# A change to a kernel

A Trainium2 kernel in raw Bass. Each change is traced through the code before it is run; then its result is given, and at the end why.

## The inputs

From the reference program:

~~~python
kernel_name = 'mk_conv_attn_hybrid_d2_conv_nchw256_r2_dcbaa4'
~~~

The reference program's inputs, by name, type and shape:

~~~text
x: float32 [4, 128, 32, 32]
L0_conv_Wq: float32 [16, 128]
L0_conv_bq: float32 [16]
L0_conv_Wk: float32 [16, 128]
L0_conv_bk: float32 [16]
L0_conv_Wv: float32 [128, 128]
L0_conv_bv: float32 [128]
L0_conv_gamma: float32 [1]
L1_attn_qkv_w: float32 [128, 2048]
L1_attn_qkv_b: float32 [2048]
L1_attn_lunchbox: float32 [128, 32]
L1_attn_proj_w: float32 [1024, 128]
L1_attn_proj_b: float32 [128]
L1_ffn_router_w: float32 [8, 128]
L1_ffn_w1: float32 [8, 341, 128]
L1_ffn_w2: float32 [8, 128, 341]
L1_ffn_w3: float32 [8, 341, 128]
~~~

## The kernel

This version passes the check below. Parts that the changes do not touch are left out, as marked.

~~~python
from contextlib import ExitStack
import concourse.bass as bass
from concourse import mybir
ALU = mybir.AluOpType
ACT = mybir.ActivationFunctionType
AX_X = mybir.AxisListType.X
F32 = mybir.dt.float32
F32R = mybir.dt.float32r
BF16 = mybir.dt.bfloat16
I32 = mybir.dt.int32
P = 128
C_IDENT = 0
C_LOW = 128
C_RANK = 129
C_BASE = 137
C_TILE = 145
FFN_MAX = 72
C_ROW = C_TILE + FFN_MAX
C_DIGIT = C_ROW + 1
C_IOTA = C_DIGIT + FFN_MAX
C_HIGH = C_IOTA + P
C_COLS = C_HIGH + 16
class Uses:
    def __init__(self, filled, drained, total, **first):
        self.filled, self.drained, self.total, self.first = filled, drained, total, first
    def before(self, i, use, n=0):
        return i * self.total + (self.first[use] + n + 1)
    def after(self, i, use, n=0):
        return i * self.total + (self.first[use] + n + 2)
    def full(self, i, use, n=0):
        return i * self.total + (self.first[use] + n + 1)
def conv_attn_moe_kernel(nc, x, cst, tri, tokid, pad_ids, wqk, bqk, wvT, bvB, gammaB, wq, bq, lunch, wvD, bvD, wp, bpB,
                         routerT, w13, w2T, out):
    IMAGES, C, N = x.shape
    TILES = N // P
    TOKENS = IMAGES * N
    DQK = 16
    STACK = 4 * DQK
    HEADS = wp.shape[1]
    EXPERTS = routerT.shape[1]
    HID2 = w13.shape[2]
    HID = HID2 // 2
    CHUNK = -(-HID // 3)
    REGION = TOKENS
    FFN_TILES = 2 * TOKENS // P + EXPERTS
    assert FFN_TILES == FFN_MAX
    RESULTS = 2 * TOKENS + 2 * EXPERTS * P
    HALVES = 2 * IMAGES
    SLOTS8 = 8
    GROUPS = FFN_TILES // SLOTS8
    assert GROUPS % 2 == 1
    AHEAD = 6
    H13 = 170
    W_A = HID2 // 2 + 1
    SLOTS = pad_ids.shape[0] * pad_ids.shape[1]
    HALF = N // 2
    VCOLS = C + 1
    ids_dram = nc.dram_tensor("ids_dram", [SLOTS, 1], I32, kind="Internal").ap()
    ln2_dram = nc.dram_tensor("ln2_dram", [TOKENS, C], F32, kind="Internal").ap()
    y_dram = nc.dram_tensor("y_dram", [RESULTS, C], F32, kind="Internal").ap()
    with ExitStack() as ctx:
        def sb(name, shape, dt=F32):
            return ctx.enter_context(nc.sbuf_tensor(name + "_sb", shape, dt))
        def psum(name, shape):
            return ctx.enter_context(nc.psum_tensor(name, shape, F32))
        def sem(name):
            return ctx.enter_context(nc.semaphore(name))
# ... lines 68 to 80 left out
        bpB_s = sb("bpB_s", [P, C])
# ... lines 82 to 101 left out
        t1 = sb("t1", [P, TILES, C])
# ... lines 103 to 107 left out
        ln1 = sb("ln1", [P, TILES, C])
        lnT = sb("lnT", [P, N])
        lnT_hi = sb("lnT_hi", [P, N], F32R)
        lnT_lo = sb("lnT_lo", [P, N], F32R)
# ... lines 112 to 163 left out
        def place(cols):
            used[0] += cols
            assert used[0] <= TILES * N
            return spare[:, used[0] - cols:used[0]]
# ... lines 168 to 184 left out
        K = TILES // 2
        A = [Uses(sem("a_filled0"), sem("a_drained0"), 6 + TILES, qk=0, xt=1, v=2, scores=3, rows=3 + TILES, ln2=4 + TILES, route=5 + TILES),
             Uses(sem("a_filled1"), sem("a_drained1"), 5 + TILES, qk=0, xt=1, v=2, scores=3, rows=3 + TILES, ln2=4 + TILES)]
        S = [Uses(sem("s_filled0"), sem("s_drained0"), K + 1 + HEADS // 2, scores=0, rank=K, weff=K + 1),
             Uses(sem("s_filled1"), sem("s_drained1"), K + HEADS // 2, scores=0, weff=K)]
        Cb = [Uses(sem("c_filled0"), sem("c_drained0"), K + 3, pv=0, ln1=K, qsum=K + 1, attn=K + 2),
              Uses(sem("c_filled1"), sem("c_drained1"), K + 2, pv=0, ln1=K, attn=K + 1)]
        def routed(bank, i, use):
            past = isinstance(i, int) and i == IMAGES - 1
            first = bank.first["ln2" if "ln2" in bank.first else "rank"]
            return i + 1, use, -first if past else 0
# ... lines 196 to 199 left out
        STACK_STEPS, MAX_STEPS, NORM_STEPS, GATE_STEPS = 3, 4, 24, 23
        LN1_STEP, SECOND_STEP, BOTH_STEP, SLOT_STEP = 8, 6, 11, 15
        LN2_STEP = (20, 24)
        G_STEP = (13, 16)
        setup, den_ready, tok_step, bias_added = sem("setup"), sem("den_ready"), sem("tok_step"), sem("bias_added")
        heads_made, weff_high, lnT_split = sem("heads_made"), sem("weff_high"), sem("lnT_split")
        MAX_BESIDE = [[0], [1], [2], [3], [4], [5], [6], [7]]
# ... lines 207 to 220 left out
        def experts_loop(eng, tile, begin=lambda group, groups: None):
            def body(first, groups):
                for j in range(groups * SLOTS8):
                    tile(first + j, j % SLOTS8, j)
            begin(0, 1)
            body(0, 1)
            for g in range((GROUPS - 3) // 2):
                begin(g * 2 + 1, 2)
                body(g * (2 * SLOTS8) + SLOTS8, 2)
            begin(GROUPS - 2, 2)
            body((GROUPS - 2) * SLOTS8, 2)
        def wait_apart(eng, s, value):
            eng.wait_ge(s, value)
            eng.sem_inc(waits_passed, 1)
        def at_least(eng, s, value):
            if not isinstance(value, int) or value > 0:
                eng.wait_ge(s, value)
        def gathered_value(t, k):
            return (t - k) * (16 // SLOTS8) + 16
# ... lines 240 to 257 left out
            def store_ln2(i):
                sp.wait_ge(norm_step, i * NORM_STEPS + NORM_STEPS)
                sp.dma_start(ln2_dram[bass.ds(i * N, N), :].rearrange("(n p) c -> p n c", p=P), ln2[:]).then_inc(ln2_stored, 16)
            def load_x(i):
                sp.wait_ge(A[1].filled, A[1].full(i - 1, "v"))
                sp.dma_start(xc[:], x[bass.ds(i, 1)].rearrange("i c n -> c (i n)")).then_inc(x_loaded, 16)
# ... lines 264 to 288 left out
        def _(pe):
            def mm(bank, lhsT, rhs, start=True, stop=True):
                return nc.tensor.matmul(bank, lhsT, rhs, start=start, stop=stop)
            def project_qk(i):
                pe.wait_ge(x_loaded, i * 16 + 16)
                for h in range(2):
                    pe.wait_ge(A[h].drained, A[h].before(i, "qk"))
                    mm(bank_a[h][:, :], wqk_s[:], xc[:, h * HALF:(h + 1) * HALF]).then_inc(A[h].filled, 1)
            def project_xt(i):
                for h in range(2):
                    pe.wait_ge(A[h].drained, A[h].before(i, "xt"))
                    for j in range(4):
                        n = 4 * h + j
                        last = nc.tensor.transpose(bank_a[h][:, j * C:(j + 1) * C], xc[:, n * P:(n + 1) * P], ident)
                    last.then_inc(A[h].filled, 1)
            def project_v(i):
                for h in range(2):
                    pe.wait_ge(A[h].drained, A[h].before(i, "v"))
                    for j in range(4):
                        n = 4 * h + j
                        last = mm(bank_a[h][:, j * C:(j + 1) * C], xc[:, n * P:(n + 1) * P], wvT_s[:])
                    last.then_inc(A[h].filled, 1)
            def scores_by_query(i, n):
                if n == 0:
                    pe.wait_ge(stack_step, i * STACK_STEPS + (STACK_STEPS + 1))
                for h in range(2):
                    pe.wait_ge(A[h].drained, A[h].before(i, "scores", n))
                    mm(bank_a[h][:, :], q_stack[0:STACK, n * P:(n + 1) * P],
                       k_stack[0:STACK, h * HALF:(h + 1) * HALF]).then_inc(A[h].filled, 1)
            def max_rows(i):
                pe.wait_ge(max_step, i * MAX_STEPS + MAX_STEPS)
                for h in range(2):
                    pe.wait_ge(A[h].drained, A[h].before(i, "rows"))
                    for j in range(4):
                        last = nc.tensor.transpose(bank_a[h][0:STACK + 2, j * P:(j + 1) * P], max_cols[:, 4 * h + j, :], ident)
                    last.then_inc(A[h].filled, 1)
            def scores_by_key(i, m):
                if m == 0:
                    for h in range(2):
                        pe.wait_ge(A[h].drained, A[h].after(i, "rows"))
                s = S[m % 2]
                pe.wait_ge(s.drained, s.before(i, "scores", m // 2))
                for h in range(2):
                    last = mm(bank_s[m % 2][:, h * HALF:(h + 1) * HALF], k_stack[:, m * P:(m + 1) * P],
                              q_stack[:, h * HALF:(h + 1) * HALF])
                last.then_inc(s.filled, 1)
            def weigh_values(i, n):
                if n == 0:
                    for s in S:
                        pe.wait_ge(s.drained, s.after(i, "scores", TILES // 2 - 1))
                c = Cb[n % 2]
                pe.wait_ge(c.drained, c.before(i, "pv", n // 2))
                for m in range(TILES):
                    last = mm(bank_c[n % 2][:, 0:VCOLS], probs[:, m, n * P:(n + 1) * P], v_ext[:, m, :],
                              start=(m == 0), stop=(m == TILES - 1))
                last.then_inc(c.filled, 1)
            def turn_half(bank, src, h):
                for j in range(4):
                    last = nc.tensor.transpose(bank[:, j * C:(j + 1) * C], src[:, 4 * h + j, :], ident)
                return last
            def turn_ln1(i, h):
                pe.wait_ge(norm_step, i * NORM_STEPS + LN1_STEP // 2 * (h + 1))
                pe.wait_ge(Cb[h].drained, Cb[h].before(i, "ln1"))
                turn_half(bank_c[h], ln1, h).then_inc(Cb[h].filled, 1)
            def head_sums(i):
                for h in range(2):
                    pe.wait_ge(Cb[h].drained, Cb[h].after(i, "ln1"))
                for hd in range(HEADS):
                    last = mm(bank_c[0][:, 2 * hd:2 * hd + 2], wq_s[:, hd * P:(hd + 1) * P], ln1_sum[:, :])
                last.then_inc(Cb[0].filled, 1)
            def head_weight(i, hd):
                pe.wait_ge(norm_step, i * NORM_STEPS + G_STEP[hd // 4])
                s = S[hd % 2]
                pe.wait_ge(s.drained, s.before(i, "weff", hd // 2))
                for h in range(2):
                    for n, (g, w) in enumerate(((g_wv_hi, wp_hi), (g_wv_hi, wp_lo), (g_wv_lo, wp_hi))):
                        last = mm(bank_s[hd % 2][:, h * HALF:(h + 1) * HALF], g[:, hd, :],
                                  w[:, 4 * h:4 * h + 4, :].rearrange("p k c -> p (k c)"), start=(n == 0), stop=(n == 2))
                last.then_inc(s.filled, 1)
            def biases(i):
                for h in range(2):
                    pe.wait_ge(Cb[h].drained, Cb[h].before(i, "attn"))
                    for hd in range(4):
                        mm(bank_c[h][:, hd * C:(hd + 1) * C], g_bv[:, 4 * h + hd:4 * h + hd + 1].broadcast_to([P, P]),
                           wp_sum[:], start=(hd == 0), stop=False)
            def linear_attention(i, h, k):
                if k == 0:
                    pe.wait_ge(lnT_split, 2 * i + 2)
                    for s in S:
                        pe.wait_ge(s.drained, s.after(i, "weff", 2 * h + 1))
                for n, (t, w) in enumerate(((lnT_hi, weff_hi), (lnT_hi, weff_lo), (lnT_lo, weff_hi))):
                    last = mm(bank_c[h][:, :], t[:, k:N:HEADS], w[:, k, 4 * h:4 * h + 4, :].rearrange("p h c -> p (h c)"),
                              start=False, stop=(k == HEADS - 1 and n == 2))
                if k == HEADS - 1:
                    last.then_inc(Cb[h].filled, 1)
            def turn_ln2(i, h):
                pe.wait_ge(norm_step, i * NORM_STEPS + LN2_STEP[h])
                pe.wait_ge(A[h].drained, A[h].before(*routed(A[h], i, "ln2")))
                turn_half(bank_a[h], ln2, h).then_inc(A[h].filled, 1)
            def route(i, h):
                if h == 0:
                    pe.wait_ge(A[0].drained, A[0].before(*routed(A[0], i, "route")))
                pe.wait_ge(A[h].drained, A[h].after(*routed(A[h], i, "ln2")))
                for n in range(4 * h, 4 * h + 4):
                    last = mm(bank_a[0][:, n * EXPERTS:(n + 1) * EXPERTS], lnT[:, n * P:(n + 1) * P], routerT_s[:])
                if h == 1:
                    last.then_inc(A[0].filled, 1)
            def rank(i):
                pe.wait_ge(gate_step, i * GATE_STEPS + BOTH_STEP)
                pe.wait_ge(S[0].drained, S[0].before(*routed(S[0], i, "rank")))
                W = TILES * EXPERTS
                flat = both[:].rearrange("p n e -> p (n e)")
                mm(bank_s[0][:, 0:W], tri_s[:, 0:P], flat, stop=False)
                for n in range(1, TILES):
                    mm(bank_s[0][:, n * EXPERTS:W], tri_s[:, P:2 * P], flat[:, 0:W - n * EXPERTS], start=False, stop=False)
                for n in range(TILES):
                    last = mm(bank_s[0][:, W:W + EXPERTS], tri_s[:, P:2 * P], both[:, n, :], start=False, stop=(n == TILES - 1))
                last.then_inc(S[0].filled, 1)
            def pass_routing():
                for bank, uses in ((A[0], 2), (A[1], 1), (S[0], 1)):
                    pe.wait_ge(bank.drained, bank.before(0, "rank" if bank is S[0] else "ln2"))
                    pe.sem_inc(bank.filled, uses)
                    pe.sem_inc(bank.drained, uses)
            def image(i, first=False, last=False):
                for n in range(TILES):
                    weigh_values(i, n)
                    if first and n == 0:
                        pass_routing()
                    if not first and n == 3:
                        for h in range(2):
                            turn_ln2(i - 1, h)
                    if not first and n == 4:
                        for h in range(2):
                            route(i - 1, h)
                if not last:
                    project_qk(i + 1)
                    project_xt(i + 1)
                if first:
                    pe.wait_ge(loaded["attn"], 16 * 7)
                    pe.wait_ge(heads_made, 5)
                turn_ln1(i, 0)
                if not first:
                    rank(i - 1)
                turn_ln1(i, 1)
                head_sums(i)
                if not last:
                    project_v(i + 1)
                for hd in range(HEADS):
                    head_weight(i, hd)
                    if not last:
                        for n in MAX_BESIDE[hd]:
                            scores_by_query(i + 1, n)
                    if hd == 3:
                        biases(i)
                    if hd >= 4:
                        for k in (2 * (hd - 4), 2 * (hd - 4) + 1):
                            linear_attention(i, 0, k)
                if not last:
                    max_rows(i + 1)
                for k in range(HEADS):
                    linear_attention(i, 1, k)
                    if not last:
                        scores_by_key(i + 1, k)
# ... lines 452 to 472 left out
            def turn_x(t, k):
                at_least(pe, x_lo_ready, t - 1)
                pe.wait_ge(gathered[k], gathered_value(t, k))
                nc.tensor.transpose(bank_a[k % 2][:, 0:P], x_rows[k], ident).then_inc(x_turned, 1)
            def hidden13(t, k, e):
                pe.wait_ge(x_lo_ready, t + 1)
                at_least(pe, hidden_ready, t - 1)
                hi, lo = x_hi[k % 2], x_lo[k % 2]
                for h, cols in enumerate((slice(0, W_A), slice(W_A, HID2))):
                    dst = bank_s[k % 2][:, H13 + cols.start:H13 + cols.stop]
                    for n, (x_part, w_part) in enumerate(((hi, w13_hi), (hi, w13_lo), (lo, w13_hi))):
                        last = mm(dst, x_part[:], w_part.rearrange("p (e h) -> p e h", h=HID2)[:, bass.ds(e, 1), cols].rearrange("p a h -> p (a h)"), start=(n == 0), stop=(n == 2))
                last.then_inc(h13_ready, 1)
            def turn_hidden(t, k):
                pe.wait_ge(hidden_ready, t + 1)
                at_least(pe, hiddenT_ready, t)
                for c in range(3):
                    last = nc.tensor.transpose(bank_c[0][0:CHUNK, c * P:(c + 1) * P], hidden[k % 2][:, c * CHUNK:(c + 1) * CHUNK], ident)
                last.then_inc(hidden_turned, 1)
            def result(t, k, e):
                pe.wait_ge(hiddenT_ready, t + 1)
                at_least(pe, y_kept, t)
                for c in range(3):
                    rows = min(CHUNK, HID - c * CHUNK)
                    last = mm(bank_c[1][:, 0:C], hiddenT[k % 2][0:rows, c, :],
                              w2_s[c][0:rows, bass.ds(e, 1), :].rearrange("p a c -> p (a c)"), start=(c == 0), stop=(c == 2))
                last.then_inc(y_ready, 1)
            def tile(t, k, j):
                hidden13(t, k, experts[j + 2])
                if not isinstance(t, int) or t + 2 < FFN_TILES:
                    turn_x(t + 2, (k + 2) % SLOTS8)
                if not isinstance(t, int) or t >= 1:
                    turn_hidden(t - 1, (k - 1) % SLOTS8)
                if not isinstance(t, int) or t >= 2:
                    result(t - 2, (k - 2) % SLOTS8, experts[j])
            experts = []
            def load_experts(group, groups):
                bits = (EXPERTS - 1).bit_length()
                numbers = nc.values_load_multi_w_load_instructions(table[0:1, bass.ds(group, groups)], engines=[mybir.EngineType.PE],
                                                                   min_val=0, max_val=EXPERTS ** (SLOTS8 + 2) - 1)[1]
                experts[:] = [(number >> (bits * j)) & (EXPERTS - 1) for n, number in enumerate(numbers)
                              for j in range(2 if n else 0, SLOTS8 + 2)]
# ... lines 515 to 540 left out
        def _(act):
            def stack_sums(i):
                for h in range(2):
                    act.wait_ge(A[h].filled, A[h].full(i, "qk"))
                    act.wait_ge(stack_step, i * STACK_STEPS + 1)
                    nc.scalar.activation(qk_sum[:, h * HALF:(h + 1) * HALF], bank_a[h][:, :], ACT.Identity,
                                         bias=vec_s[:, 0:1]).then_inc(A[h].drained, 1)
            def keep_xt(i):
                for h in range(2):
                    if not isinstance(i, int) or i > 0:
                        act.wait_ge(Cb[h].drained, Cb[h].after(i - 1, "pv", K - 1))
                    act.wait_ge(A[h].filled, A[h].full(i, "xt"))
                    nc.scalar.copy(xt[:, 4 * h:4 * h + 4, :], bank_a[h][:, :].rearrange("p (n c) -> p n c", c=C)).then_inc(A[h].drained, 1)
            def max_rows(i):
                for h in range(2):
                    act.wait_ge(A[h].filled, A[h].full(i, "rows"))
                    nc.scalar.copy(q_stack[STACK:STACK + 2, h * HALF:(h + 1) * HALF],
                                   bank_a[h][STACK:STACK + 2, :]).then_inc(A[h].drained, 1)
            def exps(i, m):
                s = S[m % 2]
                act.wait_ge(s.filled, s.full(i, "scores", m // 2))
                nc.scalar.activation(probs[:, m, :], bank_s[m % 2][:, :], ACT.Exp, scale=DQK ** -0.5).then_inc(s.drained, 1)
            def split_w13(part):
                act.wait_ge(w13_loaded, 16)
                for c in Cb:
                    act.wait_ge(c.filled, c.full(IMAGES - 1, "attn"))
                nc.scalar.copy(w13_hi[:, part], w13_raw[:, part]).then_inc(w13_parts, 1)
            def keep_ln1T(i):
                for h in range(2):
                    act.wait_ge(Cb[h].filled, Cb[h].full(i, "ln1"))
                    nc.scalar.activation(lnT[:, h * HALF:(h + 1) * HALF], bank_c[h][:, :], ACT.Identity,
                                         accum_out=ln1_sum[:, h:h + 1]).then_inc(Cb[h].drained, 1)
            def keep_weff(i):
                for hd in range(HEADS):
                    s = S[hd % 2]
                    act.wait_ge(s.filled, s.full(i, "weff", hd // 2))
                    nc.scalar.copy(weff_hi[:, :, hd, :], bank_s[hd % 2][:, :].rearrange("p (k c) -> p k c", c=C)).then_inc(weff_high, 1)
            def keep_ln2T(i, h):
                act.wait_ge(A[h].filled, A[h].full(*routed(A[h], i, "ln2")))
                nc.scalar.copy(lnT[:, h * HALF:(h + 1) * HALF], bank_a[h][:, :]).then_inc(A[h].drained, 1)
            def gate_exps(i):
                act.wait_ge(gate_step, i * GATE_STEPS + SECOND_STEP)
                nc.scalar.activation(prob[:].rearrange("p n e -> p (n e)"), logit[:].rearrange("p n e -> p (n e)"), ACT.Exp)
                nc.scalar.activation(second[:], lesser[:], ACT.Exp).then_inc(exp_ready, 1)
            def image(i, first=False, last=False):
                if not first:
                    for h in range(2):
                        keep_ln2T(i - 1, h)
                    gate_exps(i - 1)
                if not last:
                    stack_sums(i + 1)
                    keep_xt(i + 1)
                keep_ln1T(i)
                keep_weff(i)
                if not last:
                    max_rows(i + 1)
                    for m in range(TILES):
                        exps(i + 1, m)
# ... lines 599 to 612 left out
            def silu(t, k):
                act.wait_ge(h13_ready, t + 1)
                at_least(act, hidden_ready, t - 1)
                nc.scalar.activation(silu1[k % 2], bank_s[k % 2][:, H13:H13 + HID], ACT.Silu).then_inc(silu_ready, 1)
            def high_part(t, k):
                act.wait_ge(x_turned, t + 1)
                at_least(act, h13_ready, t - 1)
                nc.scalar.copy(x_hi[k % 2][:], bank_a[k % 2][:, 0:P]).then_inc(x_hi_ready, 1)
            def keep_y(t, k):
                act.wait_ge(y_ready, t + 1)
                if not isinstance(t, int) or t >= SLOTS8:
                    act.wait_ge(scattered[k], scattered_value(t, k) - 16)
                nc.scalar.copy(y_rows[k], bank_c[1][:, 0:C]).then_inc(y_kept, 1)
            def tile(t, k, j):
                silu(t, k)
                if not isinstance(t, int) or t + 2 < FFN_TILES:
                    high_part(t + 2, (k + 2) % SLOTS8)
                if not isinstance(t, int) or t >= 2:
                    keep_y(t - 2, (k - 2) % SLOTS8)
# ... lines 632 to 636 left out
            for h in range(HALVES):
                act.wait_ge(y_loaded[h], 32)
                for j in range(4):
                    last = nc.scalar.activation(y_in[:, h, 1, j, :], y_in[:, h, 1, j, :], ACT.Copy, scale=gates[:, 1, 4 * h + j:4 * h + j + 1])
                last.then_inc(y_scaled, 1)
        @block.vector
        def _(dve):
            V = nc.vector
            def step(ins, s, start, n):
                ins.then_inc(s, 1)
                dve.wait_ge(s, start + n)
            def bcast_e(ap):
                return ap.unsqueeze(2).broadcast_to([P, TILES, EXPERTS])
            def make_stacks(i):
                s0 = i * STACK_STEPS + 1
                for h in range(2):
                    dve.wait_ge(A[h].drained, A[h].after(i, "qk"))
                step(V.tensor_copy(qk_hi[:], qk_sum[:]), stack_step, s0, 1)
                for k, (dst, lo) in enumerate(((q_stack, 0), (k_stack, STACK))):
                    rows = slice(lo, lo + STACK)
                    V.scalar_tensor_tensor(out=dst[0:STACK, :], in0=qk_hi[rows, :].bitcast(F32), scalar=cst_s[rows, C_LOW:C_LOW + 1],
                                           in1=qk_sum[rows, :], op0=ALU.mult, op1=ALU.add).then_inc(stack_step, 1)
            def keep_v(i):
                for h in range(2):
                    dve.wait_ge(A[h].filled, A[h].full(i, "v"))
                    V.scalar_tensor_tensor(out=v_ext[:, 4 * h:4 * h + 4, 0:C], in0=bank_a[h][:, :].rearrange("p (n c) -> p n c", c=C),
                                           scalar=vec_s[:, 1:2], in1=gbv[:].unsqueeze(1).broadcast_to([P, 4, C]),
                                           op0=ALU.mult, op1=ALU.add).then_inc(A[h].drained, 1)
            def row_max(i, n):
                for h in range(2):
                    dve.wait_ge(A[h].filled, A[h].full(i, "scores", n))
                    V.reduce_max(row_max2[:, n, h:h + 1], bank_a[h][:, :], AX_X).then_inc(A[h].drained, 1)
            def negate_max(i):
                s0 = i * MAX_STEPS
                for h in range(2):
                    dve.wait_ge(A[h].drained, A[h].after(i, "scores", TILES - 1))
                step(V.tensor_reduce(neg_max[:], row_max2[:], AX_X, ALU.max, negate=True), max_step, s0, 1)
                step(V.tensor_copy(neg_max_hi[:], neg_max[:]), max_step, s0, 2)
                V.tensor_copy(max_cols[:, :, STACK], neg_max_hi[:].bitcast(F32)).then_inc(max_step, 1)
                V.tensor_tensor(max_cols[:, :, STACK + 1], neg_max[:], neg_max_hi[:].bitcast(F32), ALU.subtract).then_inc(max_step, 1)
            def attended(i, n):
                c = Cb[n % 2]
                dve.wait_ge(c.filled, c.full(i, "pv", n // 2))
                s0 = (i * TILES) + n
                V.reciprocal(rden[:, n:n + 1], bank_c[n % 2][:, C:VCOLS]).then_inc(den_ready, 1)
                dve.wait_ge(den_ready, s0 + 1)
                V.scalar_tensor_tensor(out=t1[:, n, :], in0=bank_c[n % 2][:, 0:C], scalar=rden[:, n:n + 1],
                                       in1=xt[:, n, :], op0=ALU.mult, op1=ALU.add).then_inc(c.drained, 1)
            def norm_vars(i, tiles, first, eps):
                wait_apart(dve, norm_step, i * NORM_STEPS + (first + 1))
                for n in range(tiles.start, tiles.stop):
                    last = V.bn_aggr(mean_var[:, n, :], stats[:, n, :])
                step(last, norm_step, i * NORM_STEPS, first + 2)
                V.tensor_scalar(var_eps[:, tiles], mean_var[:, tiles, 1], eps, None, ALU.add).then_inc(norm_step, 1)
            def normalise(i, src, dst, tiles, which):
                dve.wait_ge(rstd_ready, i * 4 + (which + 1))
                for n in range(tiles.start, tiles.stop):
                    last = V.tensor_scalar(dst[:, n, :], src(n), mean_var[:, n, 0:1], rstd[:, n:n + 1], ALU.subtract, ALU.mult)
                last.then_inc(norm_step, 1)
            def t1_stats(i, n):
                c = Cb[n % 2]
                dve.wait_ge(c.drained, c.after(i, "pv", n // 2))
                last = V.bn_stats(stats[:, n, :], t1[:, n, :])
                if n % 4 == 3:
                    last.then_inc(norm_step, 1)
            def head_weights(i):
                s0 = i * NORM_STEPS
                dve.wait_ge(Cb[0].filled, Cb[0].full(i, "qsum"))
                V.tensor_reduce(qsum[:], bank_c[0][:, 0:2 * HEADS].rearrange("p (h t) -> p h t", t=2), AX_X, ALU.add).then_inc(Cb[0].drained, 1)
                dve.wait_ge(Cb[0].drained, Cb[0].after(i, "qsum"))
                step(V.tensor_tensor(qsum[:], qsum[:], nbq[:], ALU.add), norm_step, s0, 9)
                step(V.tensor_scalar(g_head[:], qsum[:], lunch_sum[:, 0:1], None, ALU.mult), norm_step, s0, 10)
                V.tensor_tensor(g_bv[:], g_head[:], bvD_s[:], ALU.mult)
                for half in range(2):
                    hs = slice(4 * half, 4 * half + 4)
                    step(V.tensor_tensor(g_wv[:, hs], wvD_s[:, hs], g_head[:, hs].unsqueeze(2).broadcast_to([P, 4, C]), ALU.mult),
                         norm_step, s0, 11 + 3 * half)
                    step(V.tensor_copy(g_wv_hi[:, hs], g_wv[:, hs]), norm_step, s0, 12 + 3 * half)
                    V.tensor_tensor(g_wv_lo[:, hs], g_wv[:, hs], g_wv_hi[:, hs].bitcast(F32), ALU.subtract).then_inc(norm_step, 1)
            def low_weff(i, hd):
                s = S[hd % 2]
                dve.wait_ge(weff_high, i * HEADS + (hd + 1))
                V.tensor_tensor(weff_lo[:, :, hd, :], bank_s[hd % 2][:, :].rearrange("p (k c) -> p k c", c=C),
                                weff_hi[:, :, hd, :].bitcast(F32), ALU.subtract).then_inc(s.drained, 1)
            def linear_attended(i):
                dve.wait_ge(bias_added, i + 1)
                for h in range(2):
                    dve.wait_ge(Cb[h].filled, Cb[h].full(i, "attn"))
                    V.tensor_tensor(t2[:, bass.ds(i * TILES + 4 * h, 4), :], bank_c[h][:, :].rearrange("p (n c) -> p n c", c=C),
                                    t1[:, 4 * h:4 * h + 4, :], ALU.add).then_inc(Cb[h].drained, 1)
                    wait_apart(dve, Cb[h].drained, Cb[h].after(i, "attn"))
                    for n in range(4 * h, 4 * h + 4):
                        last = V.bn_stats(stats[:, n, :], t2[:, bass.ds(i * TILES + n, 1), :])
                    last.then_inc(norm_step, 1)
                    norm_vars(i, slice(4 * h, 4 * h + 4), 16 + 4 * h, 1e-5)
                    if h == 0:
                        norm2(i, 0)
            def norm2(i, h):
                if h == 0:
                    wait_apart(dve, ln2_stored, 16 * i + 16)
                normalise(i, lambda n: t2[:, bass.ds(i * TILES + n, 1), :], ln2, slice(4 * h, 4 * h + 4), 2 + h)
            mx, z, wmax, den = (small[:, k, :] for k in range(4))
            rev = cst_s[:, C_RANK:C_RANK + EXPERTS].unsqueeze(1).broadcast_to([P, TILES, EXPERTS])
            flat = "p n e -> p (n e)"
            def gate_chain(i, from_step):
                done = [from_step]
                def at(ins):
                    done[0] += 1
                    step(ins, gate_step, i * GATE_STEPS, done[0])
                return at
            def shift_logits(i):
                at = gate_chain(i, 0)
                psl = bank_a[0][:, 0:TILES * EXPERTS].rearrange("p (n e) -> p n e", e=EXPERTS)
                dve.wait_ge(A[0].filled, A[0].full(*routed(A[0], i, "route")))
                at(V.tensor_reduce(mx, psl, AX_X, ALU.max))
                V.tensor_tensor(logit[:], psl, bcast_e(mx), ALU.subtract).then_inc(A[0].drained, 1)
                dve.wait_ge(A[0].drained, A[0].after(*routed(A[0], i, "route")))
            def pick_equal_to_max(at, src, k):
                at(V.scalar_tensor_tensor(out=tie[:], in0=src, scalar=0.0, in1=rev, op0=ALU.is_equal, op1=ALU.mult))
                at(V.tensor_reduce(wmax, tie[:], AX_X, ALU.max))
                at(V.tensor_tensor(pick[:, k], tie[:], bcast_e(wmax), ALU.is_equal))
            def pick_first(i):
                at = gate_chain(i, 1)
                pick_equal_to_max(at, logit[:], 0)
                at(V.scalar_tensor_tensor(out=others[:].rearrange(flat), in0=pick[:, 0].rearrange(flat), scalar=-3.0e38,
                                          in1=logit[:].rearrange(flat), op0=ALU.mult, op1=ALU.add))
            def pick_second(i):
                at = gate_chain(i, 5)
                at(V.tensor_reduce(lesser[:], others[:], AX_X, ALU.max))
                at(V.tensor_tensor(others[:], others[:], bcast_e(lesser[:]), ALU.subtract))
                pick_equal_to_max(at, others[:], 1)
                at(V.tensor_tensor(both[:], pick[:, 0], pick[:, 1], ALU.add))
            def set_gates(i):
                at = gate_chain(i, SLOT_STEP)
                g = [gates[:, k, bass.ds(i * TILES, TILES)] for k in range(2)]
                at(V.tensor_reduce(z, prob[:], AX_X, ALU.add))
                at(V.reciprocal(z, z))
                at(V.tensor_tensor(second[:], second[:], z, ALU.mult))
                at(V.tensor_tensor(den, z, second[:], ALU.add))
                at(V.tensor_scalar(den, den, 1e-9, None, ALU.add))
                at(V.reciprocal(den, den))
                at(V.tensor_tensor(g[0], z, den, ALU.mult))
                at(V.tensor_tensor(g[1], second[:], den, ALU.mult))
            def set_slots(i):
                at = gate_chain(i, BOTH_STEP)
                W = TILES * EXPERTS
                dve.wait_ge(exp_ready, i + 1)
                dve.wait_ge(S[0].filled, S[0].full(*routed(S[0], i, "rank")))
                at(V.tensor_tensor(logit[:], bank_s[0][:, 0:W].rearrange("p (n e) -> p n e", e=EXPERTS),
                                   base[:].unsqueeze(1).broadcast_to([P, TILES, EXPERTS]), ALU.add))
                V.tensor_tensor(base[:], bank_s[0][:, W:W + EXPERTS], base[:], ALU.add).then_inc(S[0].drained, 1)
                at(V.tensor_tensor(pick[:], pick[:], logit[:].unsqueeze(1).broadcast_to([P, 2, TILES, EXPERTS]), ALU.mult))
                slot_f = small[:, 6:8, :].rearrange("p k n -> p (k n)")
                at(V.tensor_reduce(slot_f, pick[:].rearrange("p k n e -> p (k n) e"), AX_X, ALU.add))
                dve.wait_ge(tok_step, i + 1)
                at(V.tensor_copy(slots[:], slot_f))
            def image(i, first=False, last=False):
                half_a, half_b, t1_tile = slice(0, 4), slice(4, 8), lambda n: t1[:, n, :]
                for n in range(TILES):
                    attended(i, n)
                    if n >= 1:
                        t1_stats(i, n - 1)
                    if n == 1 and not first:
                        norm2(i - 1, 1)
                    if n == 4:
                        norm_vars(i, half_a, 0, 1e-5)
                    if n == 5:
                        if not first:
                            shift_logits(i - 1)
                        normalise(i, t1_tile, ln1, half_a, 0)
                    if n == 6 and not first:
                        pick_first(i - 1)
                t1_stats(i, TILES - 1)
                norm_vars(i, half_b, 4, 1e-5)
                if not first:
                    pick_second(i - 1)
                normalise(i, t1_tile, ln1, half_b, 1)
                if not last:
                    make_stacks(i + 1)
                if not first:
                    set_slots(i - 1)
                head_weights(i)
                if not last:
                    keep_v(i + 1)
                for hd in range(HEADS):
                    if not last:
                        for n in MAX_BESIDE[hd]:
                            row_max(i + 1, n)
                        if MAX_BESIDE[hd] and MAX_BESIDE[hd][-1] == TILES - 1:
                            negate_max(i + 1)
                    low_weff(i, hd)
                linear_attended(i)
                if not first and not last:
                    set_gates(i - 1)
            V.memset(max_cols[:], 0.0).then_inc(consts_made, 1)
            V.memset(v_ext[:, :, C:VCOLS], 1.0).then_inc(consts_made, 1)
            V.memset(k_stack[STACK:STACK + 2, :].bitcast(F32), 1.0).then_inc(consts_made, 1)
            for bank in (*A, *S, *Cb):
                dve.sem_inc(bank.drained, 1)
            for s, by in ((stack_step, 1), (tok_step, 1), (ln2_stored, 16)):
                dve.sem_inc(s, by)
            dve.wait_ge(loaded["wqk"], 48)
            dve.wait_ge(loaded["cst"], 32)
            dve.wait_ge(loaded["wv"], 32)
            V.tensor_scalar(gbv[:], bvB_s[:], vec_s[:, 1:2], None, ALU.mult).then_inc(consts_made, 1)
            dve.wait_ge(consts_made, 4)
            make_stacks(0)
            keep_v(0)
            for n in range(TILES):
                row_max(0, n)
# ... lines 847 to 855 left out
            dve.wait_ge(heads_made, 4)
            V.tensor_tensor(wp_lo[:], wp_raw, wp_hi[:].bitcast(F32), ALU.subtract).then_inc(heads_made, 1)
            image(0, first=True)
            for i in range(1, IMAGES - 1):
# ... lines 860 to 866 left out
            def ready_token(t, k):
                V.tensor_scalar(tok_slot[:, k:k + 1], ids[:, bass.ds(t, 1)], TOKENS - 1, None, ALU.bitwise_and).then_inc(slot_ready, 1)
            def ready_result(t, k):
                if not isinstance(t, int) or t >= SLOTS8:
                    dve.wait_ge(scattered[k], scattered_value(t, k) - 16)
                V.tensor_scalar(id_slot[:, k:k + 1], ids[:, bass.ds(t, 1)], 0, None, ALU.bitwise_or)
            marks = [0]
            def then(ins):
                marks[0] += 1
                step(ins, table_step, 0, marks[0])
            then(V.tensor_tensor(counts_before[:], base[:], cst_s[:, C_BASE:C_BASE + EXPERTS], ALU.subtract))
            W = TILES * EXPERTS
            dve.wait_ge(S[0].filled, S[0].full(*routed(S[0], IMAGES - 1, "rank")))
# ... lines 880 to 900 left out
            V.tensor_tensor(others[:], bank_s[0][:, 0:W].rearrange("p (n e) -> p n e", e=EXPERTS),
                            packed[:].unsqueeze(1).broadcast_to([P, TILES, EXPERTS]), ALU.add).then_inc(S[0].drained, 1)
            dve.wait_ge(S[0].drained, S[0].after(*routed(S[0], IMAGES - 1, "rank")))
            at(V.tensor_tensor(pick[:], pick[:], others[:].unsqueeze(1).broadcast_to([P, 2, TILES, EXPERTS]), ALU.mult))
            at(V.tensor_reduce(last_place[:, 0, :], pick[:].rearrange("p k n e -> p (k n) e"), AX_X, ALU.add))
# ... lines 906 to 914 left out
            V.tensor_tensor(of_tile[:, :, 2, :], of_tile[:, :, 0, :],
                            cst_s[:, C_HIGH:C_HIGH + 2 * TILES].unsqueeze(2).broadcast_to([P, 2 * TILES, FFN_TILES]), ALU.mult).then_inc(placed, 1)
            dve.wait_ge(exp_ready, IMAGES)
            set_gates(IMAGES - 1)
# ... lines 919 to 921 left out
            F = FFN_TILES
# ... lines 923 to 946 left out
            def low_part(t, k):
                dve.wait_ge(x_hi_ready, t + 1)
                V.tensor_tensor(x_lo[k % 2][:], bank_a[k % 2][:, 0:P], x_hi[k % 2][:].bitcast(F32), ALU.subtract).then_inc(x_lo_ready, 1)
            def multiply(t, k):
                dve.wait_ge(silu_ready, t + 1)
                at_least(dve, hidden_turned, t - 1)
                V.tensor_tensor(hidden[k % 2][:, 0:HID], silu1[k % 2], bank_s[k % 2][:, H13 + HID:H13 + HID2], ALU.mult).then_inc(hidden_ready, 1)
            def keep_hiddenT(t, k):
                dve.wait_ge(hidden_turned, t + 1)
                at_least(dve, y_ready, t - 1)
                V.tensor_copy(hiddenT[k % 2][0:CHUNK], bank_c[0][0:CHUNK, 0:3 * P].rearrange("p (k n) -> p k n", n=P)).then_inc(hiddenT_ready, 1)
            def tile(t, k, j):
                multiply(t, k)
                if not isinstance(t, int) or t + 2 < FFN_TILES:
                    low_part(t + 2, (k + 2) % SLOTS8)
                if not isinstance(t, int) or t >= 1:
                    keep_hiddenT(t - 1, (k - 1) % SLOTS8)
                if not isinstance(t, int) or t + AHEAD + 1 < FFN_TILES:
                    ready_token(t + AHEAD + 1, (k + AHEAD + 1) % SLOTS8)
                if not isinstance(t, int) or t + 1 < FFN_TILES:
                    ready_result(t + 1, (k + 1) % SLOTS8)
# ... lines 968 to 971 left out
            def add_first(h):
                dve.wait_ge(y_loaded[h], 32)
                for j in range(4):
                    n = 4 * h + j
                    last = V.scalar_tensor_tensor(out=y_in[:, h, 0, j, :], in0=y_in[:, h, 0, j, :], scalar=gates[:, 0, n:n + 1],
                                                  in1=t2[:, n, :], op0=ALU.mult, op1=ALU.add)
                last.then_inc(y_added, 1)
            def keep_out(h):
                dve.wait_ge(y_turned, h + 1)
                V.tensor_copy(y_out[h], bank_a[h % 2][:, :]).then_inc(out_kept, 1)
# ... lines 982 to 987 left out
        def _(pool):
            G = nc.gpsimd
            G.memset(minus_half[:], -0.5).then_inc(pool_made, 1)
            pool.wait_ge(pool_made, 1)
            def rstds(i, which):
                tiles, step_ready = slice(4 * (which % 2), 4 * (which % 2) + 4), (3, 7, 19, 23)[which]
                pool.wait_ge(norm_step, i * NORM_STEPS + step_ready)
                G.tensor_tensor(rstd[:, tiles], var_eps[:, tiles], minus_half[:, tiles], ALU.pow).then_inc(rstd_ready, 1)
            def scatter_ids(i):
                wait_apart(pool, gate_step, i * GATE_STEPS + SLOT_STEP)
                for k in range(2 * TILES):
                    G.indirect_dma_start(ids_dram, bass.IndirectOffsetOnAxis(ap=slots[:, k:k + 1], axis=0),
                                         tok[:, k:k + 1], None).then_inc(ids_stored, 16)
                wait_apart(pool, ids_stored, 16 * 2 * TILES * (i + 1))
                G.tensor_scalar(tok[:], tok[:], float(N), None, ALU.add).then_inc(tok_step, 1)
                pool.wait_ge(tok_step, i + 2)
            pool.wait_ge(ids_cleared, 16)
            pool.wait_ge(loaded["attn"], 16 * 7)
            pool.wait_ge(loaded["tok"], 16)
            def image(i, first=False):
                for which in range(2):
                    rstds(i, which)
                for h in range(2):
                    wait_apart(pool, Cb[h].drained, Cb[h].after(i, "ln1"))
                G.tensor_copy(lnT_hi[:], lnT[:]).then_inc(lnT_split, 1)
                pool.wait_ge(lnT_split, 2 * i + 1)
                G.tensor_tensor(lnT_lo[:], lnT[:], lnT_hi[:].bitcast(F32), ALU.subtract).then_inc(lnT_split, 1)
                G.tensor_tensor(t1[:], t1[:], bpB_s[:].unsqueeze(1).broadcast_to([P, TILES, C]), ALU.add).then_inc(bias_added, 1)
                if not first:
                    scatter_ids(i - 1)
                for which in range(2, 4):
                    rstds(i, which)
            image(0, first=True)
            for i in range(1, IMAGES):
                image(i)
            for k, part in enumerate((slice(0, 4 * HID2), slice(4 * HID2, W13))):
                pool.wait_ge(w13_parts, k + 1)
                G.tensor_tensor(w13_lo[:, part], w13_raw[:, part], w13_hi[:, part].bitcast(F32), ALU.subtract).then_inc(w13_low, 1)
            def gather(t, k):
                if not isinstance(t, int) or t >= SLOTS8:
                    pool.wait_ge(x_turned, t - (SLOTS8 - 1))
                wait_apart(pool, slot_ready, t + 1)
                G.indirect_dma_start(x_rows[k], None, ln2_dram, bass.IndirectOffsetOnAxis(ap=tok_slot[:, k:k + 1], axis=0)).then_inc(gathered[k], 16)
            def scatter(t, k):
                wait_apart(pool, y_kept, t + 1)
                G.indirect_dma_start(y_dram, bass.IndirectOffsetOnAxis(ap=id_slot[:, k:k + 1], axis=0), y_rows[k], None).then_inc(scattered[k], 16)
            def tile(t, k, j):
                if not isinstance(t, int) or t + AHEAD < FFN_TILES:
                    gather(t + AHEAD, (k + AHEAD) % SLOTS8)
                scatter(t, k)
            pool.wait_ge(ids_stored, 16 * 2 * TILES * (IMAGES - 1))
            pool.wait_ge(ln2_stored, 16 * IMAGES + 16)
            pool.wait_ge(rows_ready, 1)
            G.indirect_dma_start(ids_rows[:], None, ids_dram.rearrange("(a b) c -> a (b c)", b=P),
                                 bass.IndirectOffsetOnAxis(ap=tile_row[0:FFN_TILES, :], axis=0)).then_inc(ids_loaded, 16)
            pool.wait_ge(w13_low, 2)
            for t in range(AHEAD):
                gather(t, t)
            experts_loop(pool, tile)
def host_layout(np, ml, d):
    f = {k: np.ascontiguousarray(np.asarray(v)) for k, v in d.items()}
# ... lines 1049 to 1065 left out
    cst = np.concatenate([ident, low, np.tile(experts - e, (P, 1)), np.tile(e * tokens, (P, 1)), np.tile(np.arange(FFN_MAX), (P, 1)),
                          np.arange(P)[:, None], np.tile(float(experts) ** (np.arange(FFN_MAX) % 8), (P, 1)),
                          np.tile(np.arange(P), (P, 1)), np.tile(tok[0] // P + (images - 1) * n // P, (P, 1))], 1).astype(np.float32)
    rows = np.arange(P)
    pad = [np.tile(2 * tokens + P * k + rows, tokens // P) for k in range(experts)]
# ... lines 1071 to 1077 left out
    return {
# ... lines 1079 to 1081 left out
        "wvT": f["L0_conv_Wv"].T, "bvB": np.tile(f["L0_conv_bv"], (P, 1)), "gammaB": np.tile(f["L0_conv_gamma"], (P, 1)),
# ... lines 1083 to 1086 left out
        "bpB": np.tile(f["L1_attn_proj_b"], (P, 1)), "routerT": f["L1_ffn_router_w"].T,
# ... lines 1088 to 1090 left out
_ORDER = ["x", "cst", "tri", "tokid", "pad_ids", "wqk", "bqk", "wvT", "bvB", "gammaB", "wq", "bq", "lunch", "wvD", "bvD", "wp",
          "bpB", "routerT", "w13", "w2T"]
def kernel(**inputs):
# ... lines 1094 to 1100 left out
    for name in _ORDER:
        a = np.ascontiguousarray(layout[name])
        arrays[f"in_{name}_dram"] = a
        args.append(nc.dram_tensor(f"in_{name}_dram", a.shape, mybir.dt.from_np(a.dtype), kind="ExternalInput").ap())
    shape = inputs["x"].shape
    flat = (shape[0], shape[1], shape[2] * shape[3])
    args.append(nc.dram_tensor("out_0_dram", flat, F32, kind="ExternalOutput").ap())
# ... lines 1108 to 1111 left out
~~~

## The check

Each version is built for the chip and then run in the instruction-level simulator with its race detector on. The run must end, and the outputs must be finite and agree with the reference within bounds. A version can fail by a data race, a semaphore race, a deadlock, NaN or inf, wrong values, a read of memory that it has not written, or a refusal by the build. The simulator fills memory that was never written with NaN and refuses most reads of bytes that still belong to an earlier tile. The race detector takes semaphore waits and drains, with what follows from them, as order. Queue order serves between TensorE's matmuls and transposes, except in the row-tile case below; on another engine it does not order a compute instruction's write after an earlier compute instruction's read, whatever the distance. It also counts as data races, when nothing orders them, two engines on one PSUM bank and 32-partition quadrant, reads included; two matmuls from different row tiles of one tiling mode into one bank and quadrant; and two Pool instructions in which different Q7 cores both read or both write the same 16 partitions, the cores being counted from each operand's start partition. A wait on an engine's compute instruction covers its earlier compute instructions. Most reads of SBUF or PSUM bytes last written under another tensor's name are refused, padding included.

## Change 1, to the kernel above

~~~diff
--- before.py
+++ after.py
@@ -570,6 +570,9 @@
                     act.wait_ge(Cb[h].filled, Cb[h].full(i, "ln1"))
                     nc.scalar.activation(lnT[:, h * HALF:(h + 1) * HALF], bank_c[h][:, :], ACT.Identity,
                                          accum_out=ln1_sum[:, h:h + 1]).then_inc(Cb[h].drained, 1)
+                for h in range(2):
+                    act.wait_ge(Cb[h].drained, Cb[h].after(i, "ln1"))
+                nc.scalar.copy(lnT_hi[:], lnT[:]).then_inc(lnT_split, 1)
             def keep_weff(i):
                 for hd in range(HEADS):
                     s = S[hd % 2]
@@ -718,6 +721,11 @@
                 dve.wait_ge(weff_high, i * HEADS + (hd + 1))
                 V.tensor_tensor(weff_lo[:, :, hd, :], bank_s[hd % 2][:, :].rearrange("p (k c) -> p k c", c=C),
                                 weff_hi[:, :, hd, :].bitcast(F32), ALU.subtract).then_inc(s.drained, 1)
+            def low_lnT(i):
+                dve.wait_ge(lnT_split, 2 * i + 1)
+                V.tensor_tensor(lnT_lo[:], lnT[:], lnT_hi[:].bitcast(F32), ALU.subtract).then_inc(lnT_split, 1)
+            def add_bias(i):
+                V.tensor_tensor(t1[:], t1[:], bpB_s[:].unsqueeze(1).broadcast_to([P, TILES, C]), ALU.add).then_inc(bias_added, 1)
             def linear_attended(i):
                 dve.wait_ge(bias_added, i + 1)
                 for h in range(2):
@@ -777,7 +785,7 @@
                 at(V.reciprocal(den, den))
                 at(V.tensor_tensor(g[0], z, den, ALU.mult))
                 at(V.tensor_tensor(g[1], second[:], den, ALU.mult))
-            def set_slots(i):
+            def keep_ranks(i):
                 at = gate_chain(i, BOTH_STEP)
                 W = TILES * EXPERTS
                 dve.wait_ge(exp_ready, i + 1)
@@ -785,6 +793,8 @@
                 at(V.tensor_tensor(logit[:], bank_s[0][:, 0:W].rearrange("p (n e) -> p n e", e=EXPERTS),
                                    base[:].unsqueeze(1).broadcast_to([P, TILES, EXPERTS]), ALU.add))
                 V.tensor_tensor(base[:], bank_s[0][:, W:W + EXPERTS], base[:], ALU.add).then_inc(S[0].drained, 1)
+            def set_slots(i):
+                at = gate_chain(i, BOTH_STEP + 1)
                 at(V.tensor_tensor(pick[:], pick[:], logit[:].unsqueeze(1).broadcast_to([P, 2, TILES, EXPERTS]), ALU.mult))
                 slot_f = small[:, 6:8, :].rearrange("p k n -> p (k n)")
                 at(V.tensor_reduce(slot_f, pick[:].rearrange("p k n e -> p (k n) e"), AX_X, ALU.add))
@@ -814,7 +824,7 @@
                 if not last:
                     make_stacks(i + 1)
                 if not first:
-                    set_slots(i - 1)
+                    keep_ranks(i - 1)
                 head_weights(i)
                 if not last:
                     keep_v(i + 1)
@@ -825,6 +835,11 @@
                         if MAX_BESIDE[hd] and MAX_BESIDE[hd][-1] == TILES - 1:
                             negate_max(i + 1)
                     low_weff(i, hd)
+                    if hd == 0:
+                        low_lnT(i)
+                    if hd == 1 and not first:
+                        set_slots(i - 1)
+                add_bias(i)
                 linear_attended(i)
                 if not first and not last:
                     set_gates(i - 1)
@@ -1007,12 +1022,6 @@
             def image(i, first=False):
                 for which in range(2):
                     rstds(i, which)
-                for h in range(2):
-                    wait_apart(pool, Cb[h].drained, Cb[h].after(i, "ln1"))
-                G.tensor_copy(lnT_hi[:], lnT[:]).then_inc(lnT_split, 1)
-                pool.wait_ge(lnT_split, 2 * i + 1)
-                G.tensor_tensor(lnT_lo[:], lnT[:], lnT_hi[:].bitcast(F32), ALU.subtract).then_inc(lnT_split, 1)
-                G.tensor_tensor(t1[:], t1[:], bpB_s[:].unsqueeze(1).broadcast_to([P, TILES, C]), ALU.add).then_inc(bias_added, 1)
                 if not first:
                     scatter_ids(i - 1)
                 for which in range(2, 4):
~~~

### Trace

1. Hunks in order.
 - ACT `keep_ln1T`: two waits on `Cb[h].drained`, then a copy `lnT` → `lnT_hi`, incrementing `lnT_split`.
 - DVE `low_lnT` and `add_bias`: write `lnT_lo` and `t1`; increment `lnT_split` and `bias_added`.
 - DVE `set_slots` is split into `keep_ranks` (`logit`, `base`, `S[0].drained`) and the remainder, whose chain starts at `BOTH_STEP + 1`.
 - DVE `image`: `keep_ranks` takes the old place; `low_lnT` runs after hd 0, `set_slots` after hd 1, `add_bias` before `linear_attended`.
 - Pool `image`: two waits on `Cb` and three compute instructions leave.

2. ACT copy, read side. Is `lnT` complete when ACT reads it? Each half's activation does `.then_inc(Cb[h].drained, 1)`. With K=4, `Cb[0]` has total 7; `ln1` is use 4, so `after(0,"ln1")` is 6: 1 initial, 4 pv drains, 1 ln1 drain. For `Cb[1]`, total 6, the value is also 6. For i=1 they are 13 and 12. DVE's `qsum` drain would make 7 on `Cb[0]`, but `head_sums` first has PE wait for `after(i, "ln1")`, so it can only follow the sixth increment. No other increment can meet the wait in its place.

3. ACT copy, legality. SBUF to SBUF, fp32 in, float32r out. `keep_weff` writes `weff_hi` as a rounded high part with the same `nc.scalar.copy`, and the later subtraction reads the value through `bitcast(F32)`. The Trainium skill's ScalarE page lists a plain copy among what the engine runs, and says copy sits in every table set. DVE subtracts whatever was actually stored, so the split stays consistent.

4. ACT copy, write side. Could `lnT_hi` still be in use from image i-1? Its readers are PE's `linear_attention(i-1)` and DVE's `low_lnT(i-1)`. ACT waited for `Cb[h].full(i,"ln1")`, set by PE's `turn_ln1(i, h)`, which PE issues after all of `linear_attention(i-1, …)`. PE also waited there for `lnT_split` 2(i-1)+2, which is DVE's own increment. Both readers precede.

5. `lnT_split` now has two incrementing engines. Image 0: ACT makes 1, DVE waits `2 * i + 1` = 1 and makes 2, PE waits 2. Image 1: 3, then 4. Can ACT's 3 come before DVE's 2 or PE's wait for 2? ACT reaches it only after `turn_ln1(1, ·)`, behind PE's wait for 2 in both `linear_attention(0, h, 0)` calls. The increments form a single chain; the last image I-1 gives 2I-1 and 2I. The printed start list (`stack_step`, `tok_step`, `ln2_stored`) gives it no offset.

6. `low_lnT` data. It reads `lnT` and `lnT_hi` after the wait on ACT's copy, which itself follows both activations. Its write of `lnT_lo` meets PE's older reads through the chain of step 4. Who next overwrites `lnT`? `keep_ln2T(i, h)` on ACT, after PE's `turn_ln2(i, h)`, which waits for `norm_step` 20 or 24 of image i. Those DVE increments come from `norm2`, after `low_lnT(i)` in DVE's queue, and a wait on an engine's compute instruction covers its earlier compute instructions. The read is thus ordered before that write.

7. `add_bias`, operand `bpB_s`. Pool used to wait for `loaded["attn"]` before reading it. Does DVE have that order? For image 0, PE does `pe.wait_ge(loaded["attn"], 16 * 7)` before `turn_ln1`; DVE's `head_weights` waits for `Cb[0].full(i, "qsum")`, a later PE increment. The load precedes by that path, with the same group and count that guarded the old Pool read.

8. `add_bias`, write of `t1` after earlier DVE reads. Queue order alone does not count here. The readers are `t1_stats` and both `normalise` calls into `ln1`. The second `normalise` ends at `norm_step` 8; `head_weights` then steps through `norm_step` 9 to 15 with a DVE wait each time, the first being for s0+9. That wait covers all those reads. The writes by `attended` were closed by waits on `c.drained`. The next reader, `linear_attended`, does `dve.wait_ge(bias_added, i + 1)`, met only by the new DVE increment. Image i+1's `attended` overwrites `t1` after `wait_apart(dve, Cb[h].drained, …)` for both halves.

9. Both new DVE instructions have SBUF inputs starting at partition 0, so the different-quadrant hang the Trainium skill describes for VectorE has no such pair here.

10. `keep_ranks` and `set_slots` numbering. `keep_ranks` makes step 12; the remainder starts with `done = [12]` and makes 13, 14, 15. Pool's `scatter_ids` waits for `SLOT_STEP` = 15, after the copy into `slots`. `set_gates` still starts at 16, later in DVE's queue. `logit` is closed by the step-12 wait before `pick` is multiplied. `base` is read by the first add and written afterwards behind that wait; its write is covered by the wait for step 13.

11. Does anything between the two parts touch `pick`, `logit` or `small`? `head_weights`, `keep_v`, `row_max`, `negate_max`, `low_weff` and `low_lnT` name none of them. `slots` may still be in use by older scatters: `dve.wait_ge(tok_step, i + 1)` is kept. In image 1, `set_slots(0)` waits for 1, the initial value; in image 2, `set_slots(1)` waits for 2, from `scatter_ids(0)`, which Pool ran during image 1.

12. Deadlock question: `low_lnT` sits in DVE's hd loop. ACT issues its copy before `keep_weff`, and DVE's `low_weff(i,0)` needs `weff_high`, so the copy is already issued. PE needs `lnT_split` 2i+2 only at hd 4; by then it has issued `head_weight` 0 to 4 and scores up to 4. `head_weight(2)` needs `low_weff(0)`, and `head_weight(3)` needs `low_weff(1)`. DVE at hd 0 and 1 waits for nothing from PE beyond hd 1. `set_slots` after hd 1 needs only `tok_step`, already issued by Pool in the previous image.

13. Pool in image i: `rstds` 0 and 1, then `scatter_ids(i-1)` at gate step 15, then `rstds` 2 and 3. DVE needs the latter only in `linear_attended`, after step 15 is made. No cycle closes.

14. Removed Pool waits: what did they guard besides the departed instructions? `rstds` 2 and 3 overwrite `rstd`, read by the `ln1` normalisations; `norm_step` 19 and 23 lie after those. `scatter_ids` has its own waits. After the images, `w13_lo` waits for `w13_parts`, and ACT made those after `c.full(IMAGES - 1, "attn")` on both banks, hence after PE's last use of `lnT_hi` and `lnT_lo`. The gathers follow `ln2_stored` 16·IMAGES+16, which is after DVE's last normalisation and therefore after `add_bias`. The placement of the spare areas is in left-out lines.

15. PSUM: no new bank access; `keep_ranks` stays where `set_slots` released `S[0]`, so `weff` on that bank starts behind the same drain.

16. Weighing. No fault follows on any schedule. The riskiest new access is DVE's in-place write of `t1` after its own reads, closed by `step(V.tensor_tensor(qsum[:], qsum[:], nbq[:], ALU.add), norm_step, s0, 9)`; next is the two-engine `lnT_split`, closed by PE's wait before `turn_ln1`. The forecast is that the version passes, with a small remainder for the unprinted lines.

Verdict before the run: it passes the check (chance of passing: 88 in 100).

### Result

The version passed the check. It also gave the right result on a Trainium2 chip.

## Why change 1 passed

A near version deadlocked:

~~~text
DeadlockException: Deadlock detected!
simulate(): machine quiescent with 36 timeline(s) still parked — deadlock:
  core 0 I-6166: parked on SemWait { wait: SyncWait { sync_type: semaphore, id: 117, ant_name: Some("s_filled0"), wait_mode: sem_ge_imm, wait_value: Some(15), wait_reg: None }, receive_overhead_ns: 8 }
  core 0 I-730: parked on SemWait { wait: SyncWait { sync_type: semaphore, id: 118, ant_name: Some("s_drained0"), wait_mode: sem_ge_imm, wait_value: Some(15), wait_reg: None }, receive_overhead_ns: 29 }
[cut]
~~~

From that version to this one:

~~~diff
--- before.py
+++ after.py
@@ -786,5 +786,5 @@
                 at(V.tensor_tensor(g[0], z, den, ALU.mult))
                 at(V.tensor_tensor(g[1], second[:], den, ALU.mult))
-            def set_slots(i):
+            def keep_ranks(i):
                 at = gate_chain(i, BOTH_STEP)
                 W = TILES * EXPERTS
@@ -794,4 +794,6 @@
                                    base[:].unsqueeze(1).broadcast_to([P, TILES, EXPERTS]), ALU.add))
                 V.tensor_tensor(base[:], bank_s[0][:, W:W + EXPERTS], base[:], ALU.add).then_inc(S[0].drained, 1)
+            def set_slots(i):
+                at = gate_chain(i, BOTH_STEP + 1)
                 at(V.tensor_tensor(pick[:], pick[:], logit[:].unsqueeze(1).broadcast_to([P, 2, TILES, EXPERTS]), ALU.mult))
                 slot_f = small[:, 6:8, :].rearrange("p k n -> p (k n)")
@@ -822,4 +824,6 @@
                 if not last:
                     make_stacks(i + 1)
+                if not first:
+                    keep_ranks(i - 1)
                 head_weights(i)
                 if not last:
~~~

The easiest place to break is the PSUM tensor `bank_s[0]`, which holds the `rank` result and then `head_weight(i, 0)`. PE's `pe.wait_ge(s.drained, s.before(i, "weff", hd // 2))` asks for 1·9 + 5 + 1 = 15 in image 1. The fifteenth increment is the rank drain, `.then_inc(S[0].drained, 1)` on the `base` add. The new call `keep_ranks(i - 1)` before `head_weights(i)` issues it ahead of DVE's hd loop.

In the near version that add was still inside `set_slots(i - 1)`, called after `low_weff` at hd 1. DVE stops first at `row_max(2, 0)`, whose scores PE issues only after `head_weight(1, 0)`. Behind it `low_weff(1, 0)` waits for `weff_high`; ACT's `keep_weff` waits for `s_filled0` 15, which `head_weight(1, 0)` would raise; PE waits for `s_drained0` 15, whose increment stands later in DVE's queue. The message prints both waits, each at 15. Among the printed waits only ACT's in `keep_weff` asks `s_filled0` for 15 and only PE's in `head_weight` asks `s_drained0` for 15; DVE's own wait is not among the lines shown.

The rule comes from the code: an in-order queue must not stand before a wait that its own later increment has to satisfy. Only the two adds that read the bank, the second of which carries the drain, must be early; the remaining `set_slots` work releases no PSUM bank and can stay after hd 1. In the original kernel the whole of `set_slots` ran before `head_weights`.

The trace in hindsight. Step 15 decided it: `keep_ranks` releases `S[0]` where `set_slots` had done, so `weff` finds its drain. Step 12 shows the hd loop free of a cycle.

Two steps are false in detail. Step 8, "`norm_step` 9 to 15 with a DVE wait each time": the waits are for 9, 10, 11, 12, 14 and 15; increment 13 is a bare `.then_inc`. The wait for 9 still covers the `t1` reads. Step 13, "only in `linear_attended`": `rstds` 3 is consumed by `norm2(i, 1)`, called in the next image at `n == 1`; no cycle follows.

The placement of the spare areas in step 14 rested on left-out lines; the pass settles that no checked fault arose there, and the chip's result was right too.

To carry over. When a block that drains a PSUM bank is moved later on its engine, check that the drain still stands before that engine's first wait which depends on the bank's next fill; splitting off the drain allows the rest to move.
